# A change to a kernel

A Trainium2 kernel in raw Bass. Each change is traced through the code before it is run; then its result is given, and at the end why.

## The inputs

From the reference program:

~~~python
kernel_name = 'mk_gnn_preln_d4_gnn_r8_d6eeb2'
~~~

The reference program's inputs, by name, type and shape:

~~~text
x: float32 [1250, 512]
src: int32 [21250]
dst: int32 [21250]
edge_attr_128: float32 [21250, 128]
edge_weight: float32 [21250]
edge_weight1: float32 [21250, 1]
L0_gnn_W_self: float32 [512, 512]
L0_gnn_W_neigh: float32 [512, 512]
L0_gnn_bias: float32 [512]
L0_gnn_gamma: float32 [512]
L0_gnn_beta: float32 [512]
L1_gnn_W1: float32 [512, 256]
L1_gnn_b1: float32 [256]
L1_gnn_W2: float32 [256, 512]
L1_gnn_b2: float32 [512]
L2_gnn_W1: float32 [512, 640]
L2_gnn_b1: float32 [512]
L2_gnn_W2: float32 [512, 512]
L2_gnn_b2: float32 [512]
L2_gnn_W_ih: float32 [1536, 512]
L2_gnn_W_hh: float32 [1536, 512]
L2_gnn_b_ih: float32 [1536]
L2_gnn_b_hh: float32 [1536]
L2_gnn_gamma: float32 [512]
L2_gnn_beta: float32 [512]
L2_gnn_run_mean: float32 [512]
L2_gnn_run_var: float32 [512]
L3_gnn_W: float32 [512, 512]
L3_gnn_b: float32 [512]
~~~

## The kernel

This version passes the check below. Parts that the changes do not touch are left out, as marked.

~~~python
from contextlib import ExitStack
import numpy as np
import concourse.bass as bass
from concourse import mybir
F32 = mybir.dt.float32
I32 = mybir.dt.int32
F32R = mybir.dt.float32r
BF16 = mybir.dt.bfloat16
ALU = mybir.AluOpType
ACT = mybir.ActivationFunctionType
AX_X = mybir.AxisListType.X
P = 128
# ... lines 13 to 17 left out
NT = -(-N // P)
KT = D // P
LAST = N - (NT - 1) * P
JV = E // P
REST = E - JV * P
COL = 8
J = -(-(JV + 1) // COL) * COL
PAIR = 2 * P
CELLS = NT * NT
# ... lines 27 to 32 left out
SPAN = 512 // (CELLS + 1)
SPANS = -(-J // SPAN)
# ... lines 35 to 54 left out
def build_gnn(nc, x_in, src_in, dst_in, attr_in, w_in, w1_in, w_self, w_neigh, b0, gamma0, beta0,
# ... lines 56 to 60 left out
    stored_blocks = ["w1h", "hh0", "hh1", "hh2", "w3"]
    wt_names = stored_blocks + ["m0", "m1", "m2"]
# ... lines 63 to 69 left out
    ys_dram = nc.dram_tensor("ys", (P, NT * D), F32, kind="Internal").ap()
    adj3_dram = nc.dram_tensor("adj3", (P, AW), F32, kind="Internal").ap()
    w1e_dram = nc.dram_tensor("wt_w1e", (P, D), F32, kind="Internal").ap()
    with ExitStack() as ctx:
        def sb(name, shape, dt=F32):
            return ctx.enter_context(nc.sbuf_tensor(name, shape, dt))
        def sem(name):
            return ctx.enter_context(nc.semaphore(name))
# ... lines 78 to 94 left out
        arena = sb("arena", [P, 2 * AW + 3 * NT * D])
# ... lines 96 to 108 left out
        pay1 = sb("pay1", [P, J, 4])
        idx1 = sb("idx1", [P, J], I32)
        idx2 = sb("idx2", [P, J], I32)
        pay2 = sb("pay2", [P, J, 2])
# ... lines 113 to 116 left out
        mv = sb("mv", [P, NT, 2])
        rstd = sb("rstd", [P, NT])
        one_mv = sb("one_mv", [P, 2])
        one_rstd = sb("one_rstd", [P, 1])
        deg = sb("deg", [P, 2 * NT])
        invc = sb("invc", [P, NT])
        dinv = sb("dinv", [P, NT])
        dmask = sb("dmask", [P, NT])
        tabf = sb("tabf", [P, 4])
        places_at = sb("places_at", [1, WORDS + DST_PAIRS], I32)
        cells_at = places_at[:, 0:WORDS]
        dst_at = places_at[:, WORDS:]
        gidx = sb("gidx", [P, 2 * SPAN], I32)
        cring = tiles[:, 3, 0:2 * SPAN * 4].rearrange("p (a c w) -> p a c w", a=2, c=SPAN)
        pb = [ctx.enter_context(nc.psum_tensor(f"pb{n}", [P, 512], F32)) for n in range(8)]
        adj3 = adj.rearrange("p (m c d) -> p m c d", m=2, c=CELLS)
        wst = g[:, 0:2 * KT * 640].rearrange("p (b k f) -> p b k f", b=2, k=KT)
        B1 = CELLS + 1
# ... lines 135 to 153 stand in the diff
        assert scur[0] <= 2 * AW
        xf = xs.rearrange("p t d -> p (t d)")
        cursor = [0]
        def temp(words, dt=F32):
            a = xf[:, cursor[0]:cursor[0] + words]
            cursor[0] += words
            return a if dt is F32 else a.bitcast(dt)
        srci, dsti = temp(J, I32), temp(J, I32)
# ... lines 162 to 168 stand in the diff
        iob = temp(52).bitcast(BF16)
        iob_f = temp(J)
        tri = temp(P)
        onesq = temp(P)
        ptot = temp(B2)
        pcum = temp(B2)
        before = temp(B1)
        base_i = temp(B1, I32)
        base_t = temp(B1, I32)
        cnts = temp(B1)
        cnti = temp(B1, I32)
        nsup = temp(B1)
        endp = temp(B1)
        offs = temp(B1)
        pidx = temp(3)
        cmp_t = temp(B1)
        assert cursor[0] <= NT * D
        assert GROUP * P + GROUP // 2 * 3 * P <= arena.shape[1] - 3 * AW
# ... lines 187 to 240 left out
        adj_part3 = adj[:, at3:at3 + 2 * NT * P].rearrange("p (b s d) -> p b s d", b=2, s=NT)
        b1_v, bx_v, by_v, bz_v, bw_v, cr_v, cz_v, cn_v = (vec2[:, k] for k in range(8))
        sc_v, sh_v = free[:, 0:D], free[:, D:2 * D]
        mean_v = vec[:, 2]
        var_v = tiles[:, 0]
        one_more = vec[:, 0]
        ering_high = sb_under("ering_high", [P, 2, D], F32R)
        ering = sb("ering", [P, COL, EW])
        assert over_rows + 9 * D <= vec2_start and low.shape[1] == (KT + 1) * D
        gru_high = [[ws_high[:, 0, k] for k in range(KT)],
                    [spare_high[:, 2 + k] for k in range(KT)],
                    [spare_high[:, n] for n in (0, 1, 6, 7)],
                    [ws_high[:, 1, k] for k in range(KT)],
                    [low[:, k * D:(k + 1) * D] for k in range(KT)],
                    [low[:, KT * D:(KT + 1) * D], spare_high[:, 8], ering_high[:, 0], ering_high[:, 1]]]
        loaded = sem("loaded")
        ends_loaded = sem("ends_loaded")
        edges_loaded = sem("edges_loaded")
# ... lines 259 to 264 stand in the diff
        wt_stored = [sem(f"wt_stored{k}") for k in range(2)]
        vec_loaded = sem("vec_loaded")
        const_ready = sem("const_ready")
        zero_ready = sem("zero_ready")
        zeroed = sem("zeroed")
        cells_zeroed = sem("cells_zeroed")
        step = sem("step")
        totals_ready = sem("totals_ready")
        order_ready = [sem(f"order_ready{k}") for k in range(2)]
        sorted_all = sem("sorted_all")
        vec_folded = sem("vec_folded")
        x1_ready = sem("x1_ready")
        square_ready, root_ready = sem("square_ready"), sem("root_ready")
        sums_clear = sem("sums_clear")
        for_act, act_read = sem("for_act"), sem("act_read")
        for_dve, dve_read = sem("for_dve"), sem("dve_read")
        pool_passed = sem("pool_passed")
        c_scattered = [sem(f"c_scattered{a}") for a in range(2)]
# ... lines 283 to 327 left out
        stored = sem("stored")
        blocks = [("w1h", 0), ("hh0", 0), ("hh1", 1), ("hh2", 2), ("w3", 0), ("ih0", 0), ("ih1", 1), ("ih2", 2),
                  ("neigh", 0), ("self", 0)]
        PREFIX2_AFTER = 5
        DINV_AFTER = 1
        BN_AFTER = 4
        BEHIND = 3
        act_jobs = []
        for n, (name, third) in enumerate(blocks):
            act_jobs += [("w", n, k) for k in range(5 if n == 0 else KT)]
            if name[0:2] == "ih":
                act_jobs += [("m", third, k) for k in range(KT)] + [("c", third)]
        for t in range(NT + 1):
            act_jobs += ([("hsT", t)] if t < NT else []) + ([("zs", t - 1)] if t else [])
        h1_jobs = ["deg0", "deg1", ("h1T", 0)]
        for t in range(NT):
            h1_jobs += ([("h1T", t + 1)] if t + 1 < NT else []) + [("g1", t)]
        act_jobs += h1_jobs + [("a1T", t) for t in range(NT)]
# ... lines 346 to 352 stand in the diff
                order += ([(a, t + 2)] if t + 2 < NT else []) + [(y, t)]
            return order
        dve_jobs += [("y0", t) for t in range(NT)]
        dve_jobs += [("x1", t) for t in range(NT)] + sums_then("a1", "y1")
        dve_jobs += [("p2", t) for t in range(NT)]
        for t in range(NT):
            dve_jobs += [("hn", t), ("r", t), ("z", t), ("in", t)]
        dve_jobs += sums_then("agg3", "y3")
        V = numbered(dve_jobs)
        root_jobs = [("he", t) for t in range(NT)]
        for t in range(NT):
            root_jobs += [("y0", t), ("h1", t)] + (["dinv"] if t == DINV_AFTER else [])
        root_jobs += [(kind, t) for t in range(NT) for kind in ("n1", "h2")] + ["bn"] + [("h3", t) for t in range(NT)]
        ROOT = numbered(root_jobs)
        FIRST_ROWS = [5, 6, 7, 8, 0, 1, 2, 3, 4]
        PARTS3 = numbered([("matrix", 0)] + [("row", k) for k in FIRST_ROWS] + [("matrix", 1), ("row", 9)]
                          + [("matrix", t) for t in range(2, NT)])
        wj = {b: A[("w", b, KT - 1 if b else 4)] + 1 for b in range(len(blocks))}
# ... lines 371 to 374 left out
        def dve_bank(job):
            return pb[4 + V[job] % 4]
# ... lines 377 to 387 left out
        def _(sp):
# ... lines 389 to 391 left out
            sp.wait_ge(const_ready, 1)
# ... lines 393 to 402 left out
            part = zd // 6
            dz = dst_rows.rearrange("(p c) w -> p (c w)", p=P)
            for k in range(6):
                sp.dma_start(dz[:, k * part:(k + 1) * part], h.rearrange("p t d -> p (t d)")[:, 0:part]).then_inc(zeroed, 16)
            for n, (name, third) in enumerate(blocks):
# ... lines 408 to 416 left out
                if 1 <= n <= len(stored_blocks):
                    store_weights(sp, n - 1)
                if n == len(blocks) - 1:
                    sp.wait_ge(b2_ready, 1)
                    for k, v in enumerate((b0, gamma0, beta0)):
                        sp.dma_start(vec[:, k], v.rearrange("(a f) -> a f", a=1).to_broadcast([P, D])).then_inc(vec_loaded, 16)
# ... lines 423 to 432 left out
            for t in range(1, NT + 2):
# ... lines 434 to 436 left out
                if t >= 2:
                    sp.wait_ge(dve_read, V[("ys", t - 2)] + 1)
                    sp.dma_start(ys_dram[:, (t - 2) * D:(t - 1) * D], ye[:, t % 2]).then_inc(ye_stored[t % 2], 16)
            sp.wait_ge(c_scattered[0], 16 * SPAN * (SPANS // 2))
            sp.wait_ge(c_scattered[1], 16 * (J - SPAN * (SPANS // 2)))
# ... lines 442 to 446 left out
            sp.wait_ge(for_dve, V[("ys", NT - 1)] + 1)
# ... lines 448 to 450 left out
            sp.wait_ge(dve_read, V[("ys", NT - 1)] + 1)
# ... lines 452 to 454 left out
            turns = J // COL
            def edge_turn(i, last):
                for q in range(2):
                    sp.wait_ge(e_scattered[q], 64 * i)
                    if not last or q == 0:
# ... lines 460 to 492 left out
            sp.wait_ge(for_dve, V[("a1", NT - 1)] + 1)
            sp.dma_start(b1_v, b1_2.rearrange("(a f) -> a f", a=1).to_broadcast([P, D])).then_inc(b1_loaded, 16)
            for v, row in ((bx_v, b_ih[0:D]), (by_v, b_ih[D:2 * D]), (bz_v, b_ih[2 * D:3 * D]),
                           (bw_v, b_hh[2 * D:3 * D]), (sc_v, gamma2), (sh_v, beta2)):
                sp.dma_start(v, row.rearrange("(a f) -> a f", a=1).to_broadcast([P, D])).then_inc(vec2_loaded, 16)
            sp.dma_start(mean_v, mean2.rearrange("(a f) -> a f", a=1).to_broadcast([P, D])).then_inc(vec2_loaded, 16)
# ... lines 499 to 502 left out
            sp.dma_start(var_v, var2.rearrange("(a f) -> a f", a=1).to_broadcast([P, D])).then_inc(vec2_loaded, 16)
            sp.dma_start(vec[:, 0], b_hh[0:D].rearrange("(a f) -> a f", a=1).to_broadcast([P, D])).then_inc(vec2_loaded, 16)
            sp.dma_start(vec[:, 1], b_hh[D:2 * D].rearrange("(a f) -> a f", a=1).to_broadcast([P, D])).then_inc(vec2_loaded, 16)
# ... lines 506 to 517 left out
            for t in range(NT):
# ... lines 519 to 522 left out
                sp.wait_ge(dve_read, V[("p2", t)] + 1)
# ... lines 524 to 536 left out
            sp.dma_start(vec[:, 2], b_3.rearrange("(a f) -> a f", a=1).to_broadcast([P, D])).then_inc(vec_loaded, 16)
            sp.wait_ge(for_dve, V[("hn", NT - 1)] + 1)
# ... lines 539 to 552 left out
        @block.gpsimd
        def _(pool):
            def passed():
                pool.sem_inc(pool_passed, 1)
            nc.gpsimd.memset(srci, 0)
            nc.gpsimd.memset(dsti, NT * P)
            nc.gpsimd.memset(wt_t, 0.0)
            nc.gpsimd.memset(w1t_t, 0.0).then_inc(const_ready, 1)
            nc.gpsimd.iota(iob_f, [[1, J]], base=0, channel_multiplier=0,
                           allow_small_or_imprecise_dtypes=True)
            nc.gpsimd.iota(pidx, [[P, 3]], base=0, channel_multiplier=1,
                           allow_small_or_imprecise_dtypes=True).then_inc(iota_ready, 1)
            nc.gpsimd.memset(ident[:], 1.0).then_inc(const_ready, 1)
            nc.gpsimd.memset(tri, 1.0).then_inc(const_ready, 1)
            pool.wait_ge(const_ready, 3)
            nc.gpsimd.affine_select(out=ident[:], in_=ident[:], compare_op=ALU.is_equal, fill=0.0, base=0,
                                    pattern=[[1, P]], channel_multiplier=-1).then_inc(const_ready, 1)
            nc.gpsimd.affine_select(out=tri, in_=tri, compare_op=ALU.is_gt, fill=0.0, base=0,
# ... lines 571 to 577 stand in the diff
            pool.wait_ge(weights_copied, 1)
            passed()
            def index_span(i, a, n=SPAN):
                at_least(pool, c_scattered[a], 16 * SPAN * i)
                passed()
                c = bass.ds(SPAN * (2 * i + a), n)
                nc.gpsimd.tensor_copy(cring[:, a, 0:n], pay1[:, c, :])
                nc.gpsimd.tensor_copy(gidx[:, SPAN * a:SPAN * a + n], idx1[:, c]).then_inc(cells_indexed, 1)
            def scatter_span(i, a, prepare_next, n=SPAN):
                pool.wait_ge(cells_indexed, 2 * i + a + 1)
                passed()
                for k in range(n):
                    nc.gpsimd.indirect_dma_start(cell_rows[:, :], bass.IndirectOffsetOnAxis(gidx[:, SPAN * a + k:SPAN * a + k + 1], 0),
                                                 cring[:, a, k], None).then_inc(c_scattered[a], 16)
                if prepare_next:
                    prepare_next()
            rest = J - SPAN * (SPANS - 1)
            for n in range(len(BATCHES) - 1):
                first, last = BATCHES[n] // 2, BATCHES[n + 1] // 2 - 1
                final = n == len(BATCHES) - 2
                pool.wait_ge(order_ready[0], n + 1)
                passed()
                index_span(first, 0)
                if last > first:
                    with pool.Fori(first, last) as i:
                        scatter_span(i, 0, lambda: index_span(i, 1))
                        scatter_span(i, 1, lambda: index_span(i + 1, 0))
                scatter_span(last, 0, lambda: index_span(last, 1, rest if final else SPAN))
                scatter_span(last, 1, None, rest if final else SPAN)
# ... lines 607 to 609 left out
            turns = J // COL
# ... lines 611 to 617 left out
            def edges_there(i, q, last=False):
                pool.wait_ge(e_loaded[q], 16 * i + (32 if last and q else 16))
# ... lines 620 to 627 left out
            def weights_turn(i, with_column=None, chunks=TURN):
                for q in range(chunks // 2):
                    pool.wait_ge(dst_hot, TURN // 2 * i + q + 1)
                    hot = ohd(2 * q, 2)
                    nc.gpsimd.tensor_tensor(hot[:, :, 1:3], hot[:, :, 0:1].to_broadcast([P, 2, 2, P]),
                                            cellm[:, bass.ds(TURN * i + 2 * q, 2), 2:4].unsqueeze(3).to_broadcast([P, 2, 2, P]),
                                            ALU.mult).then_inc(weighted, 1)
                    if q == 1 and with_column is not None:
# ... lines 636 to 648 left out
            def scatter_edges(i, q, last=False):
                prepare_edges(i, q)
                edges_there(i, q, last)
# ... lines 652 to 678 left out
        def _(act):
# ... lines 680 to 689 left out
            for n in range(len(blocks)):
                m = n - 2
                if 0 <= m < len(stored_blocks):
                    act.wait_ge(wt_stored[m % 2], 16 * (m // 2 + 1) + (16 if m % 2 == 0 else 0))
                elif m >= 0:
# ... lines 695 to 711 left out
            def one_hot_sources():
                def turn(i, chunks=TURN):
                    for q in range(chunks // 2):
                        at_least(act, block_done, TURN * i + 2 * q - 6)
                        for k in (2 * q, 2 * q + 1):
                            ins = nc.scalar.activation(ohs[:, k], iota1[:], ACT.Abs,
                                                       bias=cellm[:, bass.ds(TURN * i + k, 1), 0:1].rearrange("p a w -> p (a w)"))
                        ins.then_inc(src_distance, 1)
# ... lines 720 to 727 left out
            for t in range(NT):
                if t >= 2:
                    act.wait_ge(for_dve, V[("ys", t - 2)] + 1)
# ... lines 731 to 754 left out
            for t in range(NT):
# ... lines 756 to 771 left out
                if t == 2 * KT:
                    act.wait_ge(for_dve, V[("y0", NT - 1)] + 1)
# ... lines 774 to 776 left out
            act.wait_ge(for_dve, V[("y0", NT - 1)] + 1)
# ... lines 778 to 781 left out
            nc.scalar.dma_start(vec[:, 1], b2_1.rearrange("(a f) -> a f", a=1).to_broadcast([P, D])).then_inc(vec_loaded, 16)
# ... lines 783 to 786 left out
            nc.scalar.dma_start(vec[:, 0, 0:DH], b1_1.rearrange("(a f) -> a f", a=1).to_broadcast([P, DH])).then_inc(vec_loaded, 16)
            def turned1(t):
                if t >= 2:
                    act.wait_ge(for_dve, V[("y1", t - 2)] + 1)
# ... lines 791 to 794 left out
            def h2_turned(t):
                act.wait_ge(for_dve, V[("p2", t - 2)] + 1)
                copy_job(("h2T", t), flat(h2T_high[:, t % 2]))
            turned1(0)
            for t in range(NT):
                if t + 1 < NT:
                    turned1(t + 1)
                if t == NT - 2:
                    act.wait_ge(for_dve, V[("a1", NT - 1)] + 1)
# ... lines 804 to 832 left out
            def turn(i, n, last):
                for k in range(n):
                    c = WIDE * i + k
                    if not last or k + 4 < n:
                        turned_copy(c + 4, k + 4)
                    if not last or k + 1 < n:
# ... lines 839 to 844 left out
            def high_of_turned(kind, t):
                if t:
                    act.wait_ge(for_dve, V[("hn" if kind == "hgT" else "in", t - 1)] + 1)
# ... lines 848 to 852 left out
            def high_matrix(t):
                act.wait_ge(adj3_loaded[t % 2], 16 * (t // 2 + 1))
                if t >= 2:
                    act.wait_ge(for_dve, V[("agg3", t - 2)] + 1)
# ... lines 857 to 867 left out
            for t in range(NT):
# ... lines 869 to 875 left out
                if t == NT - 1:
                    act.wait_ge(for_dve, V[("z", t)] + 1)
# ... lines 878 to 882 left out
                if t == NT - 1:
                    act.wait_ge(for_dve, V[("in", t)] + 1)
# ... lines 885 to 890 left out
            def turned3(t):
                if t >= 2:
                    act.wait_ge(for_dve, V[("y3", t - 2)] + 1)
# ... lines 894 to 903 left out
        def _(pe):
# ... lines 905 to 907 left out
            def to_dve(job):
                at_least(pe, dve_read, V[job] - 3)
                return dve_bank(job)
            def turn_tile(job, tile):
                b = to_act(job)
                k = tile.shape[-1] // P
                for q in range(k):
                    ins = nc.tensor.transpose(b[:, q * P:(q + 1) * P], tile[:, q * P:(q + 1) * P], ident[:])
                ins.then_inc(for_act, 1)
            def sort_products(job, cols):
                b = to_dve(job)
                nc.tensor.matmul(b[:, 0:cols], tri, ptot[:, 0:cols], start=True, stop=True)
                nc.tensor.matmul(b[:, 128:128 + cols], onesq, ptot[:, 0:cols], start=True, stop=True).then_inc(for_dve, 1)
            def linear(job, parts, wide):
                b, done = (to_dve(job), for_dve) if job in V else (to_act(job), for_act)
                n = sum(x.shape[1] for x, _ in parts)
                m = 0
                for x, w in parts:
                    for k in range(x.shape[1]):
                        ins = nc.tensor.matmul(b[:, 0:wide], x[:, k], w[:, k], start=m == 0, stop=m == n - 1)
                        m += 1
                ins.then_inc(done, 1)
            def turn_weights(n):
                pe.wait_ge(raw_loaded[n % 2], 16 * (n // 2 + 1))
                for k in range(5 if n == 0 else KT):
                    b = to_act(("w", n, k))
                    f = (k * P) % 640
                    for o in range(KT):
                        ins = nc.tensor.transpose(b[:, o * P:(o + 1) * P], wst[:, n % 2, o, f:f + P], ident[:])
                    ins.then_inc(for_act, 1)
            def columns(g):
                return min(SPAN, J - SPAN * g)
            def hot_span(g, n):
                return oh1[:, SPAN * g:SPAN * g + n].rearrange("p j b -> p (j b)")
            def count_span(g):
                n = columns(g) * B1
                for job, left in (("before", later[:, SPANS - 1 - g:SPANS - 1 - g + P]), ("total", ones_b)):
# ... lines 945 to 959 stand in the diff
                pe.wait_ge(hot1_ready, q + 1)
                for g in range(O_PARTS[q], O_PARTS[q + 1]):
                    count_span(g)
# ... lines 963 to 971 stand in the diff
                    sort_products("prefix2", B2)
                if blocks[n][0][0:2] == "ih":
                    gate = blocks[n][1]
                    pe.wait_ge(w2_loaded, 16)
                    pe.wait_ge(b2_ready, 1)
                    pe.wait_ge(act_read, wj[n])
                    for k in range(KT + 1):
                        job = ("m", gate, k) if k < KT else ("c", gate)
                        b = to_act(job)
                        for o in range(KT):
                            left = w2_raw[:, o, k * P:(k + 1) * P] if k < KT else b2_wide[:, o]
                            ins = nc.tensor.matmul(b[:], left, ws[:, n % 2, o], start=o == 0, stop=o == KT - 1)
                        ins.then_inc(for_act, 1)
            pe.wait_ge(sorted_all, 1)
            b = to_dve("tables")
            nc.tensor.matmul(b[0:1, 0:P], tabf[:, 0:1], ident[:], start=True, stop=True)
            nc.tensor.matmul(b[0:1, P:2 * P], tabf[:, 1:2], ident[:], start=True, stop=True)
            nc.tensor.matmul(b[0:1, 2 * P:3 * P], tabf[:, 2:3], ident[:], start=True, stop=True)
            nc.tensor.matmul(b[0:1, 3 * P:4 * P], tabf[:, 3:4], ident[:], start=True, stop=True).then_inc(for_dve, 1)
# ... lines 991 to 1005 left out
            for t in range(NT):
# ... lines 1007 to 1010 left out
                linear(("ys", t), [(hT[:, t % 2], ws[:, 1])], D)
# ... lines 1012 to 1015 left out
            def sum_neighbours(job, blocks_of, rows_of, wide):
                b = to_dve(job)
                for s in range(NT):
                    ins = nc.tensor.matmul(b[:, 0:wide], blocks_of[:, s], rows_of[:, s, 0:wide],
                                           start=s == 0, stop=s == NT - 1)
                ins.then_inc(for_dve, 1)
            def sum0(t, tiles_of):
                b = to_dve(("y0", t))
                for s in tiles_of:
                    ins = nc.tensor.matmul(b[:], matrix(0, t)[:, s], ws[:, s // KT, s % KT] if s < 2 * KT else h[:, s],
                                           start=s == 0, stop=s == NT - 1)
                if tiles_of[-1] == NT - 1:
                    ins.then_inc(for_dve, 1)
            def degrees(m):
                pe.wait_ge(deg_ready, m + 1)
                b = to_act(f"deg{m}")
                for t in range(NT):
                    ins = nc.tensor.matmul(b[:, t:t + 1], deg_parts[:, m, t], ones[:], start=True, stop=True)
                ins.then_inc(for_act, 1)
# ... lines 1035 to 1068 left out
            def turn1(t):
                pe.wait_ge(dve_read, V[("a1", t)] + 1)
# ... lines 1071 to 1084 left out
            def linear_parts(job, left_high, left_low, right_high, right_low):
                b = to_dve(job)
                for k in range(KT):
                    nc.tensor.matmul(b[:], left_high[:, k], right_high[:, k], start=k == 0, stop=False)
                    nc.tensor.matmul(b[:], left_high[:, k], right_low[:, k], start=False, stop=False)
                    ins = nc.tensor.matmul(b[:], left_low[:, k], right_high[:, k], start=False, stop=k == KT - 1)
                ins.then_inc(for_dve, 1)
# ... lines 1092 to 1098 left out
            pe.wait_ge(dve_read, V[("p2", NT - 1)] + 1)
# ... lines 1100 to 1129 left out
            def turn(i, n, first, last):
                for k in range(n):
                    if not last or k + 4 < n:
                        t_edges(i + (k + 4) // WIDE, (k + 4) % WIDE)
                    if not last or k + 3 < n:
                        m_edges(i + (k + 3) // WIDE, (k + 3) % WIDE)
                    if not (first and k == 0):
# ... lines 1137 to 1146 left out
            def turn_part(kind, t, tile):
# ... lines 1148 to 1150 left out
                for q in range(KT):
                    ins = nc.tensor.transpose(b[:, q * P:(q + 1) * P], tile[:, q * P:(q + 1) * P], ident[:])
                ins.then_inc(part_turned, 1)
# ... lines 1154 to 1158 left out
            def three_products(t, job, parts, b, first, last):
                bank = to_dve((job, t)) if first else dve_bank((job, t))
                for k in range(KT):
# ... lines 1162 to 1164 left out
                    nc.tensor.matmul(bank[:], parts[0][:, k], high_w, start=first and k == 0, stop=False)
                    nc.tensor.matmul(bank[:], parts[0][:, k], low_w, start=False, stop=False)
                    ins = nc.tensor.matmul(bank[:], parts[1][:, k], high_w, start=False, stop=last and k == KT - 1)
                if last:
                    ins.then_inc(for_dve, 1)
# ... lines 1170 to 1181 left out
            def sum_rows3(t, rows_of, first, last):
                b = to_dve(("agg3", t)) if first else dve_bank(("agg3", t))
                pe.wait_ge(low3, PARTS3[("matrix", t)] + 1)
                for k in rows_of:
                    if t == 0:
                        pe.wait_ge(low3, PARTS3[("row", k)] + 1)
                    for left, right in ((0, 0), (0, 1), (1, 0)):
                        ins = nc.tensor.matmul(b[:], a3[:, t % 2, left, k], h3[:, right, k],
                                               start=first and k == rows_of[0] and left + right == 0,
                                               stop=last and k == rows_of[-1] and left == 1)
                if last:
                    ins.then_inc(for_dve, 1)
            def sum_neighbours3(t):
                sum_rows3(t, FIRST_ROWS + [NT - 1], True, True)
            def turn3(t):
                pe.wait_ge(dve_read, V[("agg3", t)] + 1)
# ... lines 1198 to 1209 left out
                    pe.wait_ge(w3_low, KT)
                pe.wait_ge(agg_low_ready, t + 1)
                linear_parts(("y3", t), hT_high[:, t % 2], agg_low[:, t % 2], ws_high[:, 1], ws_high[:, 0])
        @block.vector
        def _(dve):
            chain = [0]
            def link(ins):
                chain[0] += 1
                ins.then_inc(step, 1)
                dve.wait_ge(step, chain[0])
            vts, vtt, vstt = nc.vector.tensor_scalar, nc.vector.tensor_tensor, nc.vector.scalar_tensor_tensor
            hz = h.rearrange("p t d -> p (t d)")
            zc = (CELL_CHUNKS + SPARE) * 4
            nc.vector.memset(hz[:, 0:zc], 0.0)
            nc.vector.memset(hz[:, zc:], 0.0).then_inc(zero_ready, 1)
            nc.vector.memset(ones_b, 1.0)
            dve.wait_ge(iota_ready, 1)
# ... lines 1227 to 1245 stand in the diff
            nc.vector.tensor_copy(st_f, t_i)
            link(nc.vector.tensor_copy(dt_f, t_j))
            vts(pay1[:, :, 0], st_f, 1.0, -1.0, ALU.add, ALU.mult)
            link(vts(pay1[:, :, 1], dt_f, 1.0, None, ALU.add))
            def whole(b):
                return b[:, 0:SPAN * B1].rearrange("p (j b) -> p b j", j=SPAN)
            dve.wait_ge(for_dve, V["before"] + 1)
            nc.vector.tensor_reduce(before, whole(dve_bank("before")), AX_X, ALU.add).then_inc(dve_read, 1)
            dve.wait_ge(for_dve, V["total"] + 1)
            nc.vector.tensor_reduce(cnts, whole(dve_bank("total")), AX_X, ALU.add).then_inc(dve_read, 1)
            dve.wait_ge(dve_read, V["total"] + 1)
            link(vts(cnts, cnts, float(P - 1), None, ALU.add))
            link(nc.vector.tensor_copy(cnti, cnts))
            link(vts(cnti, cnti, 7, None, ALU.arith_shift_right))
            link(nc.vector.tensor_copy(nsup, cnti))
            link(nc.vector.tensor_tensor_scan(endp, nsup, nsup, 0.0, ALU.add, ALU.max))
            link(vtt(offs, endp, nsup, ALU.subtract))
            link(nc.vector.memset(offs[:, B1 - 1:B1], float(CELL_CHUNKS)))
            link(vstt(before, offs, float(P), before, ALU.mult, ALU.add))
# ... lines 1265 to 1288 stand in the diff
            link(vts(tabf[:, 0:3], tabf[:, 0:3], float(CELLS - 1), float(P), ALU.min, ALU.mult))
            dve.wait_ge(b2_loaded, 16 * KT)
            nc.vector.tensor_copy(b2_wide, b2_col.unsqueeze(2).to_broadcast([P, KT, P])).then_inc(b2_ready, 1)
            nc.vector.tensor_copy(pay2[:].bitcast(I32)[:, :, 0], srci)
            link(vts(pay2[:, :, 1], dt_f, 1.0, -1.0, ALU.add, ALU.mult))
            def places(buckets, bucket_of, chunks, unit, job, idx, tab_cols, width, ready):
                ohb, csb = oh[:, 0:buckets], cs[:, 0:buckets]
                link(vtt(ohb, iob[:, 0:buckets].unsqueeze(2).to_broadcast([P, buckets, J]),
                         bucket_of.unsqueeze(1).to_broadcast([P, buckets, J]), ALU.is_equal))
                flat_oh = ohb.rearrange("p b j -> p (b j)")
                flat_cs = csb.rearrange("p b j -> p (b j)")
                link(nc.vector.tensor_tensor_scan(flat_cs, flat_oh, flat_oh, 0.0, ALU.add, ALU.max))
                link(nc.vector.tensor_copy(pcum[:, 0:buckets], csb[:, :, J - 1]))
                nc.vector.tensor_copy(ptot[:, 0:1], pcum[:, 0:1])
                vtt(ptot[:, 1:buckets], pcum[:, 1:buckets], pcum[:, 0:buckets - 1],
                    ALU.subtract).then_inc(totals_ready, 1)
                b = dve_bank(job)
                dve.wait_ge(for_dve, V[job] + 1)
                link(vts(cnts[:, 0:buckets], b[:, 128:128 + buckets], float(unit - 1), None, ALU.add))
# ... lines 1308 to 1313 left out
                link(vts(offs[:, 0:buckets], offs[:, 0:buckets], float(unit), None, ALU.mult))
                link(nc.vector.memset(offs[:, buckets - 1:buckets], float(chunks * P)))
# ... lines 1316 to 1318 left out
                ins = vts(offs[:, 0:buckets], offs[:, 0:buckets], -1.0, None, ALU.add)
                ins.then_inc(dve_read, 1)
                dve.wait_ge(dve_read, V[job] + 1)
                for lo in range(0, J, width):
                    c = slice(lo, lo + width)
                    part = sel[:, 0:buckets * width].rearrange("p (b j) -> p b j", b=buckets)
                    for q in range(buckets):
                        ins = vstt(part[:, q], csb[:, q, c], offs[:, q:q + 1], ohb[:, q, c], ALU.add, ALU.mult)
                    link(ins)
                    link(nc.vector.tensor_reduce(sum_a[:, c], part.rearrange("p b j -> p j b"), AX_X, ALU.add))
                    link(nc.vector.tensor_copy(t_i[:, c], sum_a[:, c]))
                    link(vts(t_j[:, c], t_i[:, c], 7, None, ALU.arith_shift_right))
                    link(vts(t_i[:, c], t_i[:, c], P - 1, None, ALU.bitwise_and))
                    link(nc.vector.tensor_copy(sum_a[:, c], t_i[:, c]))
                    link(nc.vector.tensor_copy(sum_b[:, c], t_j[:, c]))
                    link(vstt(sum_a[:, c], sum_a[:, c], float(chunks + SPARE), sum_b[:, c], ALU.mult, ALU.add))
                    nc.vector.tensor_copy(idx[:, c], sum_a[:, c]).then_inc(ready, 1)
                for n, col in enumerate(tab_cols):
                    link(vts(cmp_t[:, 0:buckets - 1], endp[:, 0:buckets - 1], pidx[:, n:n + 1], None, ALU.is_le))
                    link(nc.vector.tensor_reduce(tabf[:, col:col + 1], cmp_t[:, 0:buckets - 1], AX_X, ALU.add))
            places(B2, dt_b, DST_CHUNKS, PAIR, "prefix2", idx2, [3], J, order_ready[1])
            vts(tabf[:, 3:4], tabf[:, 3:4], float(NT - 1), float(D), ALU.min, ALU.mult).then_inc(sorted_all, 1)
# ... lines 1341 to 1346 left out
            def layernorm(job, dst, src):
# ... lines 1348 to 1350 left out
                link(vts(dst, src, one_mv[:, 0:1], one_rstd[:], ALU.subtract, ALU.mult))
            def read(job, emit):
                dve.wait_ge(for_dve, V[job] + 1)
                emit(dve_bank(job)).then_inc(dve_read, 1)
                dve.wait_ge(dve_read, V[job] + 1)
# ... lines 1356 to 1364 left out
            b = dve_bank("tables")
            dve.wait_ge(for_dve, V["tables"] + 1)
# ... lines 1367 to 1370 left out
            vts(top, four[:, :, 3], float(1 << 2 * FIELD), None, ALU.mult)
            link(vstt(four[:, :, 1], four[:, :, 2], float(1 << FIELD), four[:, :, 1], ALU.mult, ALU.add))
            link(vstt(four[:, :, 1], four[:, :, 0], 1.0 / (1 << FIELD), four[:, :, 1], ALU.mult, ALU.add))
# ... lines 1374 to 1376 left out
            nc.vector.tensor_copy(dst_at, b[0:1, 3 * P:3 * P + DST_PAIRS]).then_inc(dve_read, 1)
            dve.wait_ge(dve_read, V["tables"] + 1)
# ... lines 1379 to 1381 left out
            for t in range(NT):
# ... lines 1383 to 1386 left out
                read(("ys", t), lambda b: vtt(ye[:, t % 2], b[:], vec[:, 0], ALU.add))
# ... lines 1388 to 1401 left out
            def hot(i, k):
                vtt(ohd(k % TURN, 2)[:, :, 0], counting.unsqueeze(1).to_broadcast([P, 2, P]),
                    cellm[:, bass.ds(PLACED * i + k, 2), 1:2].to_broadcast([P, 2, P]), ALU.is_equal).then_inc(dst_hot, 1)
            def table_values(table, last):
                _, values = nc.values_load_multi_w_load_instructions(
                    table, engines=[mybir.EngineType.DVE], min_val=0, max_val=last,
                    skip_runtime_bounds_check_because="the table's entries are counts, cut to the last place by a minimum")
# ... lines 1409 to 1444 left out
            def degree(m, group):
                for s in range(1, NT):
                    for n, part in enumerate(group):
                        blocks_of = adj3[:, m, part.start * NT:part.stop * NT].rearrange("p (t s) d -> p t s d", s=NT)
                        total = deg_parts[:, m, part]
# ... lines 1450 to 1452 left out
                        ins = vtt(total, blocks_of[:, :, 0] if s == 1 else total, blocks_of[:, :, s], ALU.add)
                        ins.then_inc(step, 1)
# ... lines 1455 to 1465 left out
            for t in range(NT):
# ... lines 1467 to 1470 left out
                read(("y0", t), lambda b: vstt(y, b[:], invc[:, t:t + 1], y, ALU.mult, ALU.add))
# ... lines 1472 to 1474 left out
                link(vstt(y, y, one_mv[:, 0:1], vec[:, 1], ALU.subtract, ALU.mult))
# ... lines 1476 to 1478 left out
                vstt(xs[:, t], y, one_rstd[:], xs[:, t], ALU.mult, ALU.add).then_inc(step, 1)
# ... lines 1480 to 1484 left out
                vts(mv[:, t, 0:1], mv[:, t, 0:1], rstd[:, t:t + 1], -1.0, ALU.mult, ALU.mult).then_inc(norm_ready, 1)
                if t == DINV_AFTER:
# ... lines 1487 to 1490 left out
                    link(vtt(dinv[:], dinv[:], dmask[:], ALU.mult))
                    dve.sem_inc(dinv_ready, 1)
            dve.wait_ge(vec_loaded, 80)
            for t in range(NT):
                x = x1[:, t]
                read(("x1", t), lambda b: vtt(x, b[:, 0:DH], g1[:, t], ALU.add))
                link(vstt(x, x, dinv[:, t:t + 1], vec[:, 0, 0:DH], ALU.mult, ALU.add))
                vts(x, x, 0.0, dinv[:, t:t + 1], ALU.max, ALU.mult).then_inc(x1_ready, 1)
# ... lines 1499 to 1512 left out
            for t in range(NT):
# ... lines 1514 to 1519 left out
                read(("y1", t), lambda b: vstt(y, b[:], dinv[:, t:t + 1], vec[:, 1], ALU.mult, ALU.add))
                link(nc.vector.tensor_tensor_reduce(h[:, t], y, y, 1.0, 0.0, ALU.mult, ALU.add, one_rstd[:]))
                inverse_root(("n1", t), one_rstd[:], vts(one_rstd[:], one_rstd[:], 1e-24, None, ALU.max))
                link(vstt(xs[:, t], y, one_rstd[:], xs[:, t], ALU.mult, ALU.add))
# ... lines 1524 to 1542 left out
            link(vtt(sc_v, sc_v, var_v, ALU.mult))
            link(vtt(mean_v, mean_v, sc_v, ALU.mult))
# ... lines 1545 to 1553 left out
            def low(i, k):
# ... lines 1555 to 1557 left out
                vstt(low_part[:, k % 4], rows[:, k % GROUP], 0.0, high[:, k % 4].bitcast(F32), ALU.max, ALU.subtract).then_inc(msg_ready, 1)
# ... lines 1559 to 1565 left out
            def turn(i, n, first, last):
                pairs = WIDE // 2
                for k in range(n):
                    if not last or k + 2 < n:
                        message(i + (k + 2) // WIDE, (k + 2) % WIDE)
                    if not last or k + 1 < n:
                        low(i + (k + 1) // WIDE, (k + 1) % WIDE)
                    if k % 2 == 1 and not (first and k == 1):
                        add_sums(i if k > 1 else i - 1, (k // 2 - 1) % pairs)
                if last:
# ... lines 1576 to 1603 left out
            for t in range(NT):
# ... lines 1605 to 1607 left out
                def without_gates():
                    link(vtt(m, h[:, t], one_more, ALU.mult))
                    link(vtt(rest, rest, m, ALU.add))
                    link(vtt(rest, rest, sh_v, ALU.add))
                    link(vstt(m, cn_v, count, bz_v, ALU.mult, ALU.add))
# ... lines 1613 to 1617 left out
                for gate, name, c_v, b_v in ((r, "r", cr_v, bx_v), (z, "z", cz_v, by_v)):
                    read((name, t), lambda b: vstt(gate, c_v, count, b[:], ALU.mult, ALU.add))
# ... lines 1620 to 1623 left out
                link(vtt(n, n, r, ALU.mult))
                dve.wait_ge(gate_out, 3 * t + 2)
                link(vtt(z, z, sc_v, ALU.mult))
# ... lines 1627 to 1636 left out
                link(vtt(n, n, z, ALU.mult))
# ... lines 1638 to 1689 left out
~~~

## The check

Each version is built for the chip and then run in the instruction-level simulator with its race detector on. The run must end, and the outputs must be finite and agree with the reference within bounds. A version can fail by a data race, a semaphore race, a deadlock, NaN or inf, wrong values, a read of memory that it has not written, or a refusal by the build. The simulator fills memory that was never written with NaN and refuses most reads of bytes that still belong to an earlier tile.

## Change 1, to the kernel above

~~~diff
--- before.py
+++ after.py
@@ -135,19 +135,22 @@
         B2 = NT + 1
         O_PARTS = [0, 9, 18, 27, SPANS]
         BATCHES = [0, 2, 6, 14, 24, SPANS]
+        SUMMED = [0, 2, 6, 10, 14, 19, 24, 29, SPANS]
+        HALF = P // 2
         scur = [0]
         def sort_part(words, dt=F32):
             a = adj[:, scur[0]:scur[0] + words]
             scur[0] += words
             return a if dt is F32 else a.bitcast(dt)
-        oh1 = sort_part(B1 * J // 2, BF16).rearrange("p (j b) -> p j b", j=J)
+        oh1 = sort_part(B1 * SPAN * SPANS // 2, BF16).rearrange("p (j b) -> p j b", j=SPAN * SPANS)
+        sums1 = sort_part(B1 * SPANS // 2, BF16).rearrange("p (g b) -> p g b", g=SPANS)
+        more1 = sort_part(B1 * SPAN // 2 + 1, BF16)[:, 0:B1 * SPAN].rearrange("p (g b) -> p g b", g=SPAN)
         picked = sort_part(2 * SPAN * B1).rearrange("p (a j b) -> p a j b", a=2, j=SPAN)
         row_of = sort_part(SPANS * P // 2, BF16).rearrange("p (g m) -> p g m", g=SPANS)
         later = sort_part((P + SPANS) // 2 + 1, BF16)
         below = sort_part(P // 2, BF16)
         ones_b = sort_part(P // 2, BF16)
-        base_b = sort_part(B1 + 1, BF16)
-        base_hi, base_lo = base_b[:, 0:B1], base_b[:, B1 + 1:2 * B1 + 1]
+        base_b = sort_part(B1 // 2 + 1, BF16)[:, 0:B1]
         oh = sort_part(B2 * J // 2, BF16).rearrange("p (b j) -> p b j", b=B2)
         cs = sort_part(B2 * J // 2, BF16).rearrange("p (b j) -> p b j", b=B2)
         sel = sort_part(B2 * J)
@@ -162,7 +165,9 @@
         t_i = temp(J, I32)
         t_j = temp(J, I32)
         st_f, dt_f = temp(J), temp(J)
-        cell_b = temp(J // 2).bitcast(BF16)
+        cell_b = temp(SPAN * SPANS // 2).bitcast(BF16)
+        own, same = temp(SPAN * SPANS), temp(SPAN * SPANS)
+        row_p = temp(1)
         dt_b = temp(J // 2).bitcast(BF16)
         wt_t, w1t_t = temp(J), temp(J)
         sum_a, sum_b = temp(J), temp(J)
@@ -259,6 +264,7 @@
         iota_ready = sem("iota_ready")
         sort_const = sem("sort_const")
         hot1_ready = sem("hot1_ready")
+        sums1_ready = sem("sums1_ready")
         weights_copied = sem("weights_copied")
         base_ready = sem("base_ready")
         raw_loaded = [sem(f"raw_loaded{k}") for k in range(2)]
@@ -346,7 +352,7 @@
         act_jobs += [("h2T", t) for t in range(NT)]
         act_jobs += [("agg3T", t) for t in range(NT)]
         A = numbered(act_jobs)
-        dve_jobs = ["before", "total"] + [("slot", g) for g in range(SPANS)] + ["prefix2", "tables"] + [("ys", t) for t in range(NT)]
+        dve_jobs = ["before", "total"] + [("slot", n) for n in range(len(SUMMED) - 1)] + ["prefix2", "tables"] + [("ys", t) for t in range(NT)]
         def sums_then(a, y):
             order = [(a, 0), (a, 1)]
             for t in range(NT):
@@ -571,7 +577,11 @@
                                     pattern=[[1, P]], channel_multiplier=-1).then_inc(const_ready, 1)
             nc.gpsimd.iota(iota1[:], [[1, P]], base=1, channel_multiplier=0,
                            allow_small_or_imprecise_dtypes=True).then_inc(const_ready, 1)
-            nc.gpsimd.memset(onesq, 1.0).then_inc(const_ready, 1)
+            nc.gpsimd.memset(onesq, 1.0)
+            nc.gpsimd.memset(own, 0.0)
+            nc.gpsimd.memset(base_b, 0.0)
+            nc.gpsimd.memset(cell_b[:, J:], 0.0)
+            nc.gpsimd.memset(oh1[:, J:].rearrange("p j b -> p (j b)"), 0.0).then_inc(const_ready, 1)
             nc.gpsimd.memset(ones[:], 1.0).then_inc(const_ready, 1)
             pool.wait_ge(cells_zeroed, 16)
             passed()
@@ -945,15 +955,15 @@
                     ins = nc.tensor.matmul(dve_bank(job)[:, 0:n], left, hot_span(g, columns(g)), start=g == 0, stop=g == SPANS - 1)
                     if g == SPANS - 1:
                         ins.then_inc(for_dve, 1)
-            def rank_span(g):
-                b = to_dve(("slot", g))
-                n = columns(g)
-                nc.tensor.matmul(b[:, 0:n * B1], below, hot_span(g, n), start=True, stop=False)
-                for k in range(1, n):
-                    nc.tensor.matmul(b[:, k * B1:n * B1], ones_b, hot_span(g, n - k), start=False, stop=False)
-                for part in (base_hi, base_lo):
-                    ins = nc.tensor.matmul(b[:, 0:n * B1], row_of[:, g], part.unsqueeze(1).to_broadcast([P, n, B1]),
-                                           start=False, stop=part is base_lo)
+            def rank_spans(n):
+                b = to_dve(("slot", n))
+                first, last = SUMMED[n], SUMMED[n + 1]
+                pe.wait_ge(sums1_ready, n + 1)
+                nc.tensor.matmul(b[:, 0:(last - first) * B1], below, sums1[:, first:last].rearrange("p g b -> p (g b)"),
+                                 start=True, stop=False)
+                for g in range(first, last):
+                    ins = nc.tensor.matmul(b[:, (g - first) * B1:(g - first + 1) * B1], row_of[:, g], base_b,
+                                           start=False, stop=g == last - 1)
                 ins.then_inc(for_dve, 1)
             pe.wait_ge(sort_const, 1)
             for q in range(len(O_PARTS) - 1):
@@ -963,9 +973,16 @@
             pe.wait_ge(const_ready, 8)
             pe.wait_ge(base_ready, 1)
             for n in range(len(blocks)):
-                if n <= len(stored_blocks):
-                    for g in range(4 * n, 4 * n + 4 if n < len(stored_blocks) else SPANS):
-                        rank_span(g)
+                if n < 2:
+                    rank_spans(n)
+                elif n == 2:
+                    rank_spans(2)
+                    rank_spans(3)
+                elif n < 5:
+                    rank_spans(n + 1)
+                elif n == 5:
+                    rank_spans(6)
+                    rank_spans(7)
                 turn_weights(n)
                 if n == PREFIX2_AFTER:
                     pe.wait_ge(totals_ready, 1)
@@ -1227,19 +1244,21 @@
             nc.vector.tensor_copy(iob, iob_f[:, 0:104])
             vts(below, iob_f[:, 0:P], pidx[:, 0:1], None, ALU.is_gt)
             vts(later[:, 0:SPANS + P], iob_f[:, 0:SPANS + P], float(SPANS), None, ALU.is_ge)
+            link(vts(row_p, pidx[:, 0:1], float(HALF), float(-HALF), ALU.is_ge, ALU.mult))
+            vtt(row_p, row_p, pidx[:, 0:1], ALU.add)
             dve.wait_ge(ends_loaded, 16 * 4)
             vts(t_i, srci, 7, None, ALU.arith_shift_right)
             link(vts(t_j, dsti, 7, None, ALU.arith_shift_right))
             nc.vector.tensor_copy(st_f, t_i)
             link(nc.vector.tensor_copy(dt_f, t_j))
-            link(vstt(cell_b, dt_f, float(NT), st_f, ALU.mult, ALU.add))
+            link(vstt(cell_b[:, 0:J], dt_f, float(NT), st_f, ALU.mult, ALU.add))
             dve.sem_inc(sort_const, 1)
             for q in range(len(O_PARTS) - 1):
                 c = slice(SPAN * O_PARTS[q], min(SPAN * O_PARTS[q + 1], J))
                 n = c.stop - c.start
                 vtt(oh1[:, c], iob[:, 0:B1].unsqueeze(1).to_broadcast([P, n, B1]),
                     cell_b[:, c].unsqueeze(2).to_broadcast([P, n, B1]), ALU.is_equal).then_inc(hot1_ready, 1)
-            vts(row_of, iob_f[:, 0:SPANS].unsqueeze(2).to_broadcast([P, SPANS, P]), pidx[:, 0:1], None, ALU.is_equal)
+            vts(row_of, iob_f[:, 0:SPANS].unsqueeze(2).to_broadcast([P, SPANS, P]), row_p, None, ALU.is_equal)
             nc.vector.tensor_copy(dt_b, dt_f)
             vts(t_i, srci, P - 1, None, ALU.bitwise_and)
             link(vts(t_j, dsti, P - 1, None, ALU.bitwise_and))
@@ -1265,24 +1284,56 @@
             link(nc.vector.tensor_copy(base_i, before))
             vts(base_t, base_i, 255, None, ALU.bitwise_and)
             link(vts(base_i, base_i, 65280, None, ALU.bitwise_and))
-            nc.vector.tensor_copy(base_lo, base_t)
-            nc.vector.tensor_copy(base_hi, base_i).then_inc(base_ready, 1)
+            dve.wait_ge(const_ready, 7)
+            nc.vector.tensor_copy(base_b[HALF:HALF + SPANS], base_t[0:SPANS])
+            nc.vector.tensor_copy(base_b[0:SPANS], base_i[0:SPANS]).then_inc(base_ready, 1)
+            def sum_spans(n):
+                first, last = SUMMED[n], SUMMED[n + 1]
+                hot5 = oh1[:, SPAN * first:SPAN * last].rearrange("p (g j) b -> p g j b", j=SPAN)
+                total, more = sums1[:, first:last], more1[:, 0:last - first]
+                vtt(total, hot5[:, :, 0], hot5[:, :, 1], ALU.add)
+                if n:
+                    dve.wait_ge(sums1_ready, n)
+                link(vtt(more, hot5[:, :, 2], hot5[:, :, 3], ALU.add))
+                link(vtt(total, total, hot5[:, :, 4], ALU.add))
+                vtt(total, total, more, ALU.add).then_inc(sums1_ready, 1)
+            def pick_spans(n):
+                first, last = SUMMED[n], SUMMED[n + 1]
+                b = dve_bank(("slot", n))
+                dve.wait_ge(for_dve, V[("slot", n)] + 1)
+                for span in range(first, last):
+                    k = min(SPAN, J - SPAN * span)
+                    ins = vtt(picked[:, span % 2, 0:k],
+                              b[:, (span - first) * B1:(span - first + 1) * B1].unsqueeze(1).to_broadcast([P, k, B1]),
+                              oh1[:, SPAN * span:SPAN * span + k], ALU.mult)
+                    if span < last - 1:
+                        link(ins)
+                    else:
+                        ins.then_inc(dve_read, 1)
+                        dve.wait_ge(dve_read, V[("slot", n)] + 1)
+                    link(nc.vector.tensor_reduce(sum_a[:, SPAN * span:SPAN * span + k], picked[:, span % 2, 0:k], AX_X, ALU.add))
+            sum_spans(0)
+            cell5, own5, same5 = (a.rearrange("p (g j) -> p g j", j=SPAN) for a in (cell_b, own, same))
+            link(vtt(own5[:, :, 1:], cell5[:, :, 1:], cell5[:, :, 0:SPAN - 1], ALU.is_equal))
+            for d in range(2, SPAN):
+                link(vtt(same5[:, :, d:], cell5[:, :, d:], cell5[:, :, 0:SPAN - d], ALU.is_equal))
+                link(vtt(own5[:, :, d:], own5[:, :, d:], same5[:, :, d:], ALU.add))
             for n in range(len(BATCHES) - 1):
                 c = slice(SPAN * BATCHES[n], min(SPAN * BATCHES[n + 1], J))
-                for span in range(BATCHES[n], BATCHES[n + 1]):
-                    k = min(SPAN, J - SPAN * span)
-                    dve.wait_ge(for_dve, V[("slot", span)] + 1)
-                    vtt(picked[:, span % 2, 0:k], dve_bank(("slot", span))[:, 0:k * B1].rearrange("p (j b) -> p j b", j=k),
-                        oh1[:, SPAN * span:SPAN * span + k], ALU.mult).then_inc(dve_read, 1)
-                    dve.wait_ge(dve_read, V[("slot", span)] + 1)
-                    link(nc.vector.tensor_reduce(sum_a[:, SPAN * span:SPAN * span + k], picked[:, span % 2, 0:k], AX_X, ALU.add))
-                link(nc.vector.tensor_copy(t_i[:, c], sum_a[:, c]))
+                for m in range(SUMMED.index(BATCHES[n]), SUMMED.index(BATCHES[n + 1])):
+                    if 2 <= m < len(SUMMED) - 2:
+                        sum_spans(m + 1)
+                    pick_spans(m)
+                link(vtt(t_i[:, c], sum_a[:, c], own[:, c], ALU.add))
                 link(vts(t_j[:, c], t_i[:, c], 7, None, ALU.arith_shift_right))
                 link(vts(t_i[:, c], t_i[:, c], P - 1, None, ALU.bitwise_and))
                 link(nc.vector.tensor_copy(sum_a[:, c], t_i[:, c]))
                 link(nc.vector.tensor_copy(sum_b[:, c], t_j[:, c]))
                 link(vstt(sum_a[:, c], sum_a[:, c], float(CELL_CHUNKS + SPARE), sum_b[:, c], ALU.mult, ALU.add))
                 nc.vector.tensor_copy(idx1[:, c], sum_a[:, c]).then_inc(order_ready[0], 1)
+                if n == 0:
+                    sum_spans(1)
+                    sum_spans(2)
             for col in range(3):
                 link(vts(cmp_t[:, 0:CELLS], endp[:, 0:CELLS], pidx[:, col:col + 1], None, ALU.is_le))
                 link(nc.vector.tensor_reduce(tabf[:, col:col + 1], cmp_t[:, 0:CELLS], AX_X, ALU.add))
~~~

### Trace

1. Hunks in order.
 - Sort area: oh1 padded to SPAN*SPANS; sums1 and more1 added; base_b shrinks to one B1 row.
 - Temps: cell_b padded; own, same and row_p added.
 - Semaphore sums1_ready added.
 - dve_jobs: one slot job per group of SUMMED.
 - Pool: four memsets between onesq and the const_ready increment.
 - PE: rank_span becomes rank_spans, with a new schedule.
 - DVE: row_p, row_of by row_p, base_b by partition halves, sum_spans, pick_spans, own.

2. Constants. PARTS3 names rows 0 to 9, so NT=10, CELLS=100, B1=101, SPAN=5. J is a multiple of 8, `iob_f[:, 0:SPANS + P]` needs J≥128+SPANS, and the BATCHES halves need SPANS even. SUMMED ends 14,19,24,29,SPANS, which fits SPANS=34 and J=168. SPANS=32 with J=160 also satisfies these constraints, and would make `cell_b[:, J:]` empty. The definition of E is left out; the padding code has a purpose only when 5 does not divide J, so 34 and 168 are used from here, with that doubt kept.

3. Shapes. oh1: 101*170/2=8585 words, 17170 elements, an exact fit. sums1: 1717 words, 3434 elements. more1: 253 words give 506, cut to 505=5*101. base_b: 51 words give 102, cut to 101. Sort words: 8585+1717+253+1010+2176+82+64+64+51+924+924+1848=17698, against 2*AW; with cells of 128 columns that is 25600. Temps grow by 342 words to about 3600, against NT*D=5120 with KT=4. Both fit.

4. Is const_ready 7 the right number? Pool increments run: w1t_t 1, ident 2, tri 3, two affine_selects 4 and 5, iota1 6, the oh1 memset 7, ones 8. PE's wait for 8 agrees with Pool as the only source. own, base_b and cell_b precede the seventh in Pool order. The Trainium skill's GPSIMD page says each core finishes its share of one instruction before the next, and that completion needs all eight cores, so 7 covers them. `dve.wait_ge(const_ready, 7)` precedes the base_b copies, the own adds and the sums. Pool reaches 7 without needing DVE, so no cycle arises.

5. Do the padding memsets overlap DVE writes? oh1 columns 168 and 169 are Pool's; the DVE slices stop at `min(..., J)`. cell_b is now written as `cell_b[:, 0:J]`. The byte ranges are disjoint.

6. row_p: for p≥64 it is -64, then p is added, giving p-64; otherwise p. The second instruction is unlinked, but later linked operations are waited on before row_of reads it. row_of[:,g] has ones at partitions g and 64+g only. base_b holds the high part at 0..33, the low part at 64..97, and zeros elsewhere. The product is high+low of span g, as the two old matmuls gave. No unwritten row meets a zero weight.

7. Is the copy to `base_b[HALF:HALF + SPANS]` legal? It reads partitions 0..33 and writes 64..97, a quadrant start with 34 partitions. The Vector page of the Trainium skill models input and output start quadrants separately and lists only two-input mismatches as a hang; this has one input. base_t was written before a linked operation. The increment sits on the second copy, on the same in-order engine.

8. sum_spans on group 0: total=h0+h1 unlinked, more=h2+h3 linked, total+=h4 linked, total+=more increments sums1_ready. The first write is complete once the linked `more` is. Could group n overwrite more1 while n-1's last add reads it? `dve.wait_ge(sums1_ready, n)` stands before that write. Values reach at most 5, exact in bf16. Group 7 covers columns 145..169, whose last two are zeroed.

9. Order of sums: DVE does sum 0, pick 0, sums 1 and 2, pick 1; then m=2: sum 3, pick 2; m=3: sum 4, pick 3; sum 5, pick 4; sum 6, pick 5; sum 7, pick 6; pick 7. PE: rank 0 at n=0, rank 1 at n=1, ranks 2 and 3 at n=2, 4 at n=3, 5 at n=4, 6 and 7 at n=5. Rank 3 waits for sum 3, which follows pick 1, and that needs only rank 1. Rank 7 waits for sum 7, which needs pick 5, and rank 5 was issued at n=4. Prefix2 still comes at n=5. There is no cycle in the printed lines.

10. Banks: V gives slot n=2+n. Slot 4 (V=6) shares a bank with slot 0 (V=2) and waits for dve_read≥3, which is slot 0's read. pick_spans increments dve_read once per group, on its last PSUM read, and waits for n+3, which matches. Later jobs move by 26, so dve_bank turns by two; fixed-bank uses in the lines left out cannot be checked.

11. PSUM flags: the first matmul starts over up to 505 columns in one bank; each later one adds to its 101-column part. The PSUM page says start clears once and later writes add where bits are set; stop on the last part alone has no effect on data. All parts were written by the first matmul, so each adds.

12. Ranks: `below` counts lower partitions over the whole span; own counts earlier equal columns in the same partition. own5 column 0 is zero from Pool; d=1..4 add the matches, with links between uses of same. Together this numbers a bucket uniquely, partition-major within a span instead of column-major, a valid order. cell values up to 100 are exact in bf16.

13. pick_spans: one PSUM input broadcast over k, times oh1; each product is linked or waited on through dve_read before its reduce. t_i takes sum_a+own after linked reduces. The last span has k=3, within J. order_ready[0] still rises five times, so Pool's waits are met.

14. Weighing: no fault was met. The riskiest new access is the set of Pool-written zeros read on DVE and PE, closed by `dve.wait_ge(const_ready, 7)` and PE's wait for 8. What remains is the shifted bank numbering in unseen lines and the value of J. The forecast is a pass.

Verdict before the run: it passes the check (chance of passing: 83 in 100).

### Result

The version passed the check. It also gave the right result on a Trainium2 chip.

## Why change 1 passed

A near version failed with a data race:

~~~text
RaceCondition: Single-core race (core 0)
WRITE(arena) without proper synchronization with prior op WRITE(arena) which is Pool instruction #19, but this WRITE is only synchronized with Pool instructions through #11.
Prior Instruction I-508 :  PL Memset out=[dt.bfloat16@arena_set+27902:[[81920, 128], [1, 101]]] mode=Const constant=0 
Current Instruction I-6571 : DVE TensorCopy wait:S[step]>=17 out=[dt.bfloat16@arena_set+5270782:[[81920, 34], [1, 101]]] in=[dt.int32@arena_set+28490:[[40960, 34], [1, 101]]] 
~~~

From that version to this one:

~~~diff
--- before.py
+++ after.py
@@ -1285,4 +1285,5 @@
             vts(base_t, base_i, 255, None, ALU.bitwise_and)
             link(vts(base_i, base_i, 65280, None, ALU.bitwise_and))
+            dve.wait_ge(const_ready, 7)
             nc.vector.tensor_copy(base_b[HALF:HALF + SPANS], base_t[0:SPANS])
             nc.vector.tensor_copy(base_b[0:SPANS], base_i[0:SPANS]).then_inc(base_ready, 1)
@@ -1292,4 +1293,6 @@
                 total, more = sums1[:, first:last], more1[:, 0:last - first]
                 vtt(total, hot5[:, :, 0], hot5[:, :, 1], ALU.add)
+                if n:
+                    dve.wait_ge(sums1_ready, n)
                 link(vtt(more, hot5[:, :, 2], hot5[:, :, 3], ALU.add))
                 link(vtt(total, total, hot5[:, :, 4], ALU.add))
@@ -1312,5 +1315,4 @@
             sum_spans(0)
             cell5, own5, same5 = (a.rearrange("p (g j) -> p g j", j=SPAN) for a in (cell_b, own, same))
-            dve.wait_ge(const_ready, 7)
             link(vtt(own5[:, :, 1:], cell5[:, :, 1:], cell5[:, :, 0:SPAN - 1], ALU.is_equal))
             for d in range(2, SPAN):
~~~

The most fragile place is `base_b`. It used to be filled whole by DVE. Now Pool zeroes it with `nc.gpsimd.memset(base_b, 0.0)`, and DVE then fills 34 rows from partition 0 and 34 from partition 64. Nothing else orders the two engines' writes, and a late memset would erase the bases that `rank_spans` multiplies by `row_of`.

In this version `dve.wait_ge(const_ready, 7)` stands before both copies. The memset precedes, on Pool, the `oh1` memset that brings `const_ready` to 7.

In the near version the same wait came only after `sum_spans(0)`. The message names that pair: Pool's memset of [128, 101] bf16 at 27902, and the DVE copy of [34, 101] at 5270782. The difference is 64 × 81920, so this is the `HALF` copy. DVE was ordered with Pool only through #11, and the memset is #19. The rule comes from the message and the code.

The other added line, `dve.wait_ge(sums1_ready, n)`, guards `more1`. It matters most between the adjacent `sum_spans(1)` and `sum_spans(2)`, where no linked operation follows the read. The message does not mention it, and no run shown here removes it alone.

The trace in hindsight. The forecast was right. Step 4 decided it: it places the wait for 7 before the `base_b` copies. Step 8 closed `more1`. Step 14 speaks of zeros being read, while the message shows the sharper danger, two writes to `base_b`; the same line closes both.

Step 2's doubt is settled by the message: the offset 27902 is 13951 words, which is 8585+1717+253+1010+2176+82+64+64, so SPANS is 34 and J is 168. The row of 40960 words is 25600+15360, confirming step 3's KT=4. Steps 2 and 3 had inferred these, as the lines that define E, D and AW are left out. Step 10's doubt about unseen fixed banks is settled as far as the passing run reaches.

To carry over. When a buffer that one engine filled whole becomes zeroed by Pool and partly filled by DVE, check that DVE waits for the memset's count before its first write, not only before later reads. Where a scratch tile is reused by back-to-back calls, check what orders the last read before the next write.
